# A change to a kernel

A Trainium2 kernel in raw Bass. Each change is traced through the code before it is run; then its result is given, and at the end why.

## The inputs

From the reference program:

~~~python
kernel_name = 'mk_vit_tower_d2_tok_img1024_r4_3082a7'
~~~

The reference program's inputs, by name, type and shape:

~~~text
x: float32 [64, 3, 128, 128]
L0_tok_W: float32 [768, 256]
L0_tok_b: float32 [256]
L0_attn_qkv_w: float32 [768, 256]
L0_attn_qkv_b: float32 [768]
L0_attn_r_w1: float32 [64, 256]
L0_attn_r_b1: float32 [64]
L0_attn_r_w2: float32 [16, 64]
L0_attn_r_b2: float32 [16]
L0_ffn_w_gate: float32 [8, 256]
L0_ffn_w1: float32 [8, 256, 128]
L0_ffn_w2: float32 [8, 128, 256]
L0_ffn_w3: float32 [8, 256, 128]
L0_ffn_sw1: float32 [256, 256]
L0_ffn_sw2: float32 [256, 256]
L0_ffn_sw3: float32 [256, 256]
L0_ffn_expert_bias: float32 [8]
L1_attn_W_attn: float32 [256, 768]
L1_attn_W_proj: float32 [256, 256]
L1_ffn_w_up: float32 [1024, 256]
L1_ffn_w_down: float32 [256, 1024]
~~~

## The kernel

This version passes the check below. Parts that the changes do not touch are left out, as marked.

~~~python
from contextlib import ExitStack
import numpy as np
import concourse.bass as bass
from concourse import mybir
ALU = mybir.AluOpType
ACT = mybir.ActivationFunctionType
AX = mybir.AxisListType
F32 = mybir.dt.float32
BF16 = mybir.dt.bfloat16
F16 = mybir.dt.float16
P = 128
SLOTS = 8
IMGS = 8
L = 64
TILES = 4
TOK = IMGS * L
E = 256
C = E // P
# ... lines 19 to 25 left out
FF = 1024
NF = FF // P
# ... lines 28 to 36 left out
def build(nc, x, tokW, tokb, wqkv, bqk, bv, rW1, rb1, rW2, rb2, gateW, eb, w1, w3, w2, s1, s3, s2,
          wat, wpr, wup, wdn, ident, par, sel, delta, rev64, cmask, ridx, iota64, rev8, out):
    with ExitStack() as ctx:
        def sb(name, shape, dt=F32):
            return ctx.enter_context(nc.sbuf_tensor(name, shape, dt))
        def sem(name):
            return ctx.enter_context(nc.semaphore(name))
        PS = ctx.enter_context(nc.psum_tensor("PS", [P, 8, 512], F32))
# ... lines 45 to 57 left out
        wup_s = sb("wup_s", [P, C, FF]); wdn_s = sb("wdn_s", [P, NF, E])
        ident_s = sb("ident_s", [P, P]); identb = sb("identb", [P, P], BF16); identh = sb("identh", [P, P], F16)
        par_s = sb("par_s", [P, 4])
# ... lines 61 to 67 left out
        ones = sb("ones", [P, P]); mhalf = sb("mhalf", [P, 4]); phalf = sb("phalf", [P, 4])
        H = sb("H", [P, SLOTS * TILES, E])
        work = sb("work", [P, NF, TOK])
        patch = work[:, 0:KP, :]
        st = sb("st", [P, TILES, 6]); mv = sb("mv", [P, TILES, 2])
        st2 = sb("st2", [P, TILES, 6]); mv2 = sb("mv2", [P, TILES, 2])
        ve = sb("ve", [P, TILES]); rstd = sb("rstd", [P, TILES])
        ve2 = sb("ve2", [P, TILES]); rstd2 = sb("rstd2", [P, TILES])
        xn1 = sb("xn1", [P, TILES, E]); xn2 = sb("xn2", [P, TILES, E])
# ... lines 77 to 85 left out
        cand = sb("cand", [P, L]); selk = sb("selk", [P, L]); keep = sb("keep", [P, L]); bias = sb("bias", [P, L])
        mb = sb("mb", [P, NH, L], BF16)
        mx = sb("mx", [P, 2, NH])
        Pm = sb("Pm", [P, 2, NH * L]); PT = sb("PT", [P, 2, HP, P])
        rden = sb("rden", [P, NH]); yn = sb("yn", [P, E])
# ... lines 91 to 96 stand in the diff
        lg = sb("lg", [P, SLOTS * TILES, NX])
        NT = SLOTS * TILES
        CH = 2 * NT
# ... lines 100 to 125 left out
        spare = work[:, 0:NF, :].rearrange("p (n k) t -> p n (k t)", n=2)
# ... lines 127 to 129 left out
        half_t = tokW_h[:, :, :, :].rearrange("p h k n -> p (h k n)")[:, 0:NF * E]
        wup_t, wdn_t = half_q, half_t
        wup_h = half_q.rearrange("p (c n) -> p c n", c=C)
        wdn_h = half_t.rearrange("p (f n) -> p f n", f=NF)
# ... lines 134 to 154 left out
        kB = kM[:, :, :, :].rearrange("p c e t -> p c (e t)").rearrange("p c (j e q) -> p c j e q", j=IMGS, e=2)
        F = Pm
        relu_s = (th, hs)
        lin = (u, late)
# ... lines 159 to 165 left out
        g_areas = (w3_s[:, :, :, :].rearrange("p e c h -> p (e c h)"),
                   w1_s[:, :, :, :].rearrange("p e c h -> p (e c h)")[:, 0:2 * TOK],
                   wqkv_h[:, :, :, :].rearrange("p h c n -> p (h c n)")[:, C * FF:C * FF + 2 * TOK].bitcast(F32),
                   tokW_h[:, :, :, :].rearrange("p h k n -> p (h k n)")[:, NF * E:NF * E + 2 * TOK].bitcast(F32))
        g32 = [area[:, k * TOK:(k + 1) * TOK] for area in g_areas for k in range(area.shape[1] // TOK)]
        def sems(names):
            return (sem(n) for n in names.split())
        a_mm, abs_mm, abs_ok, acc_mm, b_mm, bias_ok, Bk_mm = sems("a_mm abs_mm abs_ok acc_mm b_mm bias_ok Bk_mm")
        Bk_out, Bq_mm, Bq_out, Bs_mm, Bv_mm, Bv_out = sems("Bk_out Bq_mm Bq_out Bs_mm Bv_mm Bv_out")
        diag_ok, quad_ok = sems("diag_ok quad_ok")
        cnt_mm, cnt_ok, dn_mm, embed_mm, embed_out, f0_ok = sems("cnt_mm cnt_ok dn_mm embed_mm embed_out f0_ok")
        f2_ok, g_ok, gate_mm, gex_ok, gh_out, gl_ok = sems("f2_ok g_ok gate_mm gex_ok gh_out gl_ok")
        gl_out, gT_mm, gT_ok, h1_mm, h1_out, h2_ok, quadv_ok = sems("gl_out gT_mm gT_ok h1_mm h1_out h2_ok quadv_ok")
        h3_ok, h4_ok, h5_ok, high_w, hs_ok, hs_split, k_mm = sems("h3_ok h4_ok h5_ok high_w hs_ok hs_split k_mm")
        k_out, keep_ok, lg_ok, lin_ok, loaded_A, loaded_B = sems("k_out keep_ok lg_ok lin_ok loaded_A loaded_B")
        hs_high, linv_ok = sem("hs_high"), sem("linv_ok")
        loaded_embed, loaded_experts, loaded_wat, low_w = sems("loaded_embed loaded_experts loaded_wat low_w")
        mb_ok, msq_ok, oh_ok, ohT_mm, ohT_ok, Bk1_out = sems("mb_ok msq_ok oh_ok ohT_mm ohT_ok Bk1_out")
        p_exp, p_hi_ok, p_lo_ok, p_sub, patch_in, pr_mm = sems("p_exp p_hi_ok p_lo_ok p_sub patch_in pr_mm")
        pt_mm, pt_out, pv_mm, q_mm, q_out = sems("pt_mm pt_out pv_mm q_mm q_out")
        r4_step, r8_mm, r8_ok, racc_ok, rden_ok = sems("r4_step r8_mm r8_ok racc_ok rden_ok")
        relu_ok, rg_ok, rg_step, rl_mm, routed_step = sems("relu_ok rg_ok rg_step rl_mm routed_step")
        routed_zero, rsg1, rstd1_ok, rstd2_ok, rstd3_ok = sems("routed_zero rsg1 rstd1_ok rstd2_ok rstd3_ok")
# ... lines 189 to 194 left out
        ve1_st, ve2_mv, ve2_ok, ve2_st, ve3_mv, ve3_ok = sems("ve1_st ve2_mv ve2_ok ve2_st ve3_mv ve3_ok")
        ve3_st, ve4_mv, ve4_ok, ve4_st, wz_ok, x3T_a = sems("ve3_st ve4_mv ve4_ok ve4_st wz_ok x3T_a")
        x3T_mm, x3T_v, x4T_a, x4T_mm, x4T_v, x8_ok, xn1_ok = sems("x3T_mm x3T_v x4T_a x4T_mm x4T_v x8_ok xn1_ok")
        xn2_ok, xn3_ok, xn4_ok, xT1_a, xT1_mm, xT1_v = sems("xn2_ok xn3_ok xn4_ok xT1_a xT1_mm xT1_v")
        xT1_w, xT2_a, xT2_mm, xT2_v, Y_mm, y_out = sems("xT1_w xT2_a xT2_mm xT2_v Y_mm y_out")
# ... lines 200 to 206 stand in the diff
            return value if isinstance(value, int) else eng.to_reg(value)
        steps = {}
        def after(chain, n=1):
# ... lines 210 to 212 left out
        loads_A = [raw[1], (bqk_s, bqk), (par_s, par), (rb1_s[0:64, :], rb1), (rb1_s[64:P, :], rb1), (rW2c[0:64, :], rW2),
# ... lines 214 to 223 left out
        LAST = SLOTS - 1
        block = ctx.enter_context(nc.Block())
        @block.sync
        def _(sp):
# ... lines 228 to 252 left out
            with sp.Fori(0, SLOTS) as i:
                sp.wait_ge(h5_ok, TILES * i + TILES)
                sp.dma_start(out[i, :, :, :], H[:, bass.ds(TILES * i, TILES), :]).then_inc(stored, 16)
            sp.wait_ge(stored, 16 * SLOTS)
        @block.tensor
        def _(pe):
# ... lines 259 to 360 left out
            def scores(g, pair):
# ... lines 362 to 366 left out
                else:
                    pe.wait_ge(p_sub, TILES * g + 2)
                for t in (2 * pair, 2 * pair + 1):
                    hb = (t % 2) * 256
# ... lines 371 to 373 left out
                    image_scores(t, qT, kM, hb).then_inc(s_mm, 1)
            def weights_T(g, t, half):
                if half == 0:
                    pe.wait_ge(p_exp, TILES * g + t + 1)
                    if t == 2:
                        pe.wait_ge(p_sub, TILES * g + TILES)
# ... lines 380 to 429 left out
            def A4(g, last):
                if last:
                    pe.wait_ge(Bk_out, 2)
                    pe.wait_ge(Bk1_out, 2)
# ... lines 434 to 458 left out
            for c in range(C):
                transpose_chunk(0, c, xn1, 5 - c, xn1_ok, xT1_mm)
# ... lines 461 to 467 left out
            def slot_A(i, more):
# ... lines 469 to 471 left out
                attend_second(i, lambda c: transpose_chunk(i + 1, c, xn1, 5 - c, xn1_ok, xT1_mm))
# ... lines 473 to 490 left out
            def routed_count():
                pe.wait_ge(Bv_out, 2)
# ... lines 493 to 499 stand in the diff
                    m = pe.matmul(PS[half, 2, 0:HID], one_hot_w[:, k, :], wz_k[:, k, :],
                                  start=(k < 2), stop=(k >= RB - 2))
# ... lines 502 to 528 left out
            def B1_qk(g, before):
                pe.wait_ge(x3T_a, 2 * g + 2)
                pe.wait_ge(x3T_v, 2 * g + 2)
                for c in range(C):
                    if not first(g) and c == 1:
                        pe.wait_ge(h4_ok, 2 * g - 1)
                    proj_T(4 + c, wat_h, E + c * P, (x1_hi, x1_lo), Bk_mm)
                for c in range(C):
                    if before:
                        pe.wait_ge(h5_ok, TILES * (g - 2) + 2 * c + 2)
                    elif not first(g) and c == 0:
                        pe.wait_ge(h4_ok, 1)
                    proj_T(7 - c, wat_h, c * P, (x1_hi, x1_lo), Bq_mm)
            def B1_v(g, tiles):
                halves_ = (x1_hi, x1_lo)
                for t in tiles:
                    if t == 0:
                        pe.wait_ge(Bq_out, 2 * g + 2)
                    elif t == 2:
                        pe.wait_ge(Bk1_out, 2 * g + 2)
# ... lines 549 to 556 left out
            def B2_scores(g, t):
                if t == 0:
                    pe.wait_ge(Bk_out, 2 * g + 2)
# ... lines 560 to 567 stand in the diff
                              skip_group_check=True)
                for b in range(2):
                    for c in range(C):
                        for i in range(4):
                            at, r = t * P + b * L, slice(32 * i, 32 * i + 32)
                            m = pe.matmul(PS[:, i, hb + c * P + b * L:hb + c * P + (b + 1) * L],
                                          kB[r, c, 2 * t + b, :, :], qT[r, c, at:at + L],
                                          start=False, stop=True, tile_position=(32 * i, 0), skip_group_check=True)
                m.then_inc(Bs_mm, 1)
            def B2_values(g, pair, bank):
                for t in (2 * pair, 2 * pair + 1):
                    pe.wait_ge(f2_ok, TILES * g + t + 1)
# ... lines 580 to 588 left out
            def B2_proj(g, pair, bank):
                pe.wait_ge(yT_out, 2 * g + pair + 1)
                for t in (2 * pair, 2 * pair + 1):
# ... lines 592 to 595 left out
            def B3_up(g, nxt):
                pe.wait_ge(x4T_a, 2 * g + 2)
                pe.wait_ge(x4T_v, 2 * g + 2)
                for f in range(NF):
                    if f == 2 and nxt:
                        pe.wait_ge(Bv_out, 4 * g + 8)
                    if f >= 3:
                        pe.wait_ge(g_ok, NF * g + f - 2)
# ... lines 604 to 607 left out
            def gram(g, f):
                pe.wait_ge(gl_out, NF * g + f + 1)
# ... lines 610 to 615 left out
                if f == NF - 1:
                    m.then_inc(ss_mm, 1)
            def B3_down(g, tiles):
                for t in tiles:
                    if t == 2:
                        pe.wait_ge(msq_ok, TILES * g + TILES)
                    for k, (part, f) in enumerate((part, f) for part in (G_hi, G_lo) for f in range(NF)):
                        m = pe.matmul(PS[:, 7 - t // 2, (t % 2) * E:(t % 2 + 1) * E],
                                      part[:, f, t * P:(t + 1) * P], wdn_h[:, f, :],
                                      start=(k == 0), stop=(k == 2 * NF - 1))
                    m.then_inc(dn_mm, 1)
            def B3_down_last(g):
                for f in range(NF):
                    pe.wait_ge(gl_out, NF * g + f + 1)
                    gram(g, f)
                    for t in range(TILES):
                        for part in (G_hi, G_lo):
                            m = pe.matmul(PS[:, t, 0:E], part[:, f, t * P:(t + 1) * P], wdn_h[:, f, :],
                                          start=(f == 0 and part is G_hi), stop=(f == NF - 1 and part is G_lo))
                        if f == NF - 1:
                            m.then_inc(dn_mm, 1)
            def slot_B(g, prev, nxt, routed=None):
# ... lines 638 to 641 left out
                if prev:
                    pe.wait_ge(g_ok, NF * g)
                    for f in range(NF):
                        gram(g - 1, f)
                    B3_down(g - 1, (0, 1))
                else:
                    pe.wait_ge(Bv_out, 4 * g + 4)
                    pe.wait_ge(tab_ok, 1)
                    pe.wait_ge(tabT_ok, 2)
                    pe.wait_ge(tab_lo_ok, 1)
# ... lines 652 to 658 stand in the diff
                if prev:
                    B3_down(g - 1, (2, 3))
                if routed in ("first", "batch"):
                    routed_turn(g)
                if nxt:
                    B1_qk(g + 1, prev)
                if routed in ("batch", "last"):
                    routed_sums(g)
                if nxt:
                    pe.wait_ge(Bk_out, 2 * g + 4)
                B2_values(g, 1, 4)
                if nxt:
                    B1_v(g + 1, (0,))
                B2_proj(g, 1, 4)
                if routed in ("first", "batch"):
# ... lines 674 to 676 left out
                if nxt:
# ... lines 678 to 682 left out
                if nxt:
                    if routed in ("first", "batch"):
# ... lines 685 to 689 left out
                B3_up(g, nxt)
# ... lines 691 to 718 left out
        def _(act):
            def a_A2(g, patches=lambda: None, last_x4=lambda: None):
                for c in range(C):
                    act.wait_ge(xT1_mm, 2 * g + c + 1)
                    act.activation(x1_hi[:, c, 0:TOK], PS[:, 5 - c, :], ACT.Copy).then_inc(xT1_a, 1)
# ... lines 724 to 729 left out
                act.activation(h1T[:, :], PS[:, 4, 0:TOK // 2], ACT.Relu, bias=rb1_s[:, :], scale=1 / WS).then_inc(h1_out, 1)
                keys(g, 0)
                act.wait_ge(rl_mm, g + 1)
                act.activation(t1[:, :], PS[:, 5, 0:L], ACT.Tanh, bias=rb2h[:, :], scale=0.5).then_inc(rt1, 1)
                act.wait_ge(rsg1, g + 1)
                act.activation(t2[:, :], sg1[:, :], ACT.Tanh, scale=0.5).then_inc(rt2, 1)
# ... lines 736 to 744 left out
            def keys(g, c):
                act.wait_ge(k_mm, 2 * g + c + 1)
                for e in range(2):
                    act.activation(kM[:, c, e, :], PS[:, c, :], ACT.Identity, bias=bkp[:, c, e:e + 1],
                                   scale=par_s[:, e:e + 1]).then_inc(k_out, 1)
            def exps(g, pair):
                for t in (2 * pair, 2 * pair + 1):
                    act.wait_ge(p_sub, TILES * g + t + 1)
# ... lines 753 to 761 left out
            def x4_high(g):
                for c in range(C):
                    act.wait_ge(xT2_mm, 2 * g + c + 1)
                    act.activation(x4_hi[:, c, :], PS[:, 6 + c, :], ACT.Copy).then_inc(xT2_a, 1)
            def a_A4(g):
# ... lines 767 to 770 left out
                for c in range(C):
                    act.wait_ge(hs_ok, 2 * g + c + 1)
                    act.activation(hs_hi[:, c, :], hs[:, c * TOK:(c + 1) * TOK], ACT.Copy).then_inc(hs_high, 1)
            def high_weights(n0, n1):
                for w, hi, lo in splits[n0:n1]:
                    act.activation(hi, w, ACT.Copy, scale=WS).then_inc(high_w, 1)
            def high_patches(g):
                act.wait_ge(patch_in, 16 * g)
                act.wait_ge(embed_mm, TILES * g)
                for k in range(2):
                    ks = slice(k * KP // 2, (k + 1) * KP // 2)
                    act.activation(p_hi[:, ks, :], patch[:, ks, :], ACT.Copy).then_inc(p_hi_ok, 1)
            for p in range(PARTS):
                act.wait_ge(part_in[p], 32)
                w, hi, lo = splits[0]
                act.activation(hi[:, part_k[p], :], w[:, part_k[p], :], ACT.Copy, scale=WS).then_inc(high_w, 1)
                act.activation(p_hi[:, part_k[p], :], patch[:, part_k[p], :], ACT.Copy).then_inc(p_hi_ok, 1)
# ... lines 788 to 806 left out
            def routed_tables():
                for n in range(2):
                    act.wait_ge(tab_mm, n + 1)
                    act.activation(AC[n][:, :], PS[:, 4 + 2 * n, 0:64], ACT.Copy).then_inc(tabT_ok, 1)
                act.wait_ge(tab_t, 1)
                act.activation(tabA[:, 0, :], PS[0:64, 4, 0:P], ACT.Copy).then_inc(tab_ok, 1)
            def one_hot_turned(g):
                act.wait_ge(ohT_mm, g)
                act.activation(one_hot_T, PH[0:64, :], ACT.Copy).then_inc(ohT_ok, 1)
            def routed_tanh(g, k):
                cols = slice(k * RB * HID // 2, (k + 1) * RB * HID // 2)
                act.wait_ge(wz_ok, 2 * g - 1 + k)
                act.activation(tz[:, cols], wz[:, cols], ACT.Tanh, scale=0.5).then_inc(tz_ok, 1)
            def a_B1_x(g):
                for c in range(C):
                    act.wait_ge(x3T_mm, 2 * g + c + 1)
# ... lines 823 to 832 stand in the diff
                    act.activation(qT[:, c, :], PS[:, 7 - c, :], ACT.Copy, scale=1 / WS).then_inc(Bq_out, 1)
            def a_B1_v(g, half):
                act.wait_ge(Bv_mm, TILES * g + 2 * half + 2)
                for e in range(2):
                    r = slice(e * L, (e + 1) * L)
                    act.activation(V2[r, 2 * half:2 * half + 2, :, :, e, :].rearrange("p t b h d -> p (t b) h d"),
                                   PS[r, (7, 5)[half], :].rearrange("p (j h d) -> p j h d", j=4, d=HD),
                                   ACT.Copy, scale=1 / WS).then_inc(Bv_out, 1)
            def relus(g, t):
                hb = (t % 2) * 256
                if not (first(g) and t < 2):
                    act.wait_ge(f2_ok, TILES * g + t - 1)
                act.wait_ge(Bs_mm, TILES * g + 2 * (t // 2) + 2)
                act.activation(relu_s[t % 2][:, :], PS[:, 0:4, hb:hb + 256], ACT.Relu).then_inc(relu_ok, 1)
            def lins(g, t):
                hb = (t % 2) * 256
                act.activation(lin[t % 2][:, :], PS[:, 0:4, hb:hb + 256], ACT.Relu, scale=-0.01).then_inc(lin_ok, 1)
            def quads(g, t):
                act.wait_ge(relu_ok, TILES * g + t + 1)
                v = relu_s[t % 2][:, :]
                act.activation(v, v, ACT.Square).then_inc(quad_ok, 1)
            def g_high(g, f):
                act.wait_ge(g_ok, NF * g + f + 1)
                act.activation(G_hi[:, f, :], g32[f], ACT.Copy).then_inc(gh_out, 1)
            def a_B3(g, nxt):
                if nxt:
                    relus(g + 1, 0)
                for f in range(NF):
                    act.wait_ge(up_mm, NF * g + f + 1)
                    if f == 0 and not first(g):
                        act.wait_ge(gl_out, NF * g)
# ... lines 864 to 878 stand in the diff
                    one_hot_turned(g)
# ... lines 880 to 885 stand in the diff
                    routed_tanh(g, 0)
                a_B3_x(g)
                if nxt:
                    a_B1_v(g + 1, 1)
                if routed in ("first", "batch"):
                    routed_tanh(g, 1)
                a_B3(g, nxt)
            def a_B3_x(g):
                for c in range(C):
                    act.wait_ge(x4T_mm, 2 * g + c + 1)
                    act.activation(x4_hi[:, c, :], PS[:, 6 + c, :], ACT.Copy).then_inc(x4T_a, 1)
# ... lines 897 to 902 left out
            turns(LAST, 1)
            a_B1_x(0)
# ... lines 905 to 910 stand in the diff
            act.wait_ge(V2_zero, 1)
            a_B1_v(0, 0)
# ... lines 913 to 919 stand in the diff
            with act.Fori(2, LAST - 2) as i:
                slot_B(i, True, True, routed="batch")
            slot_B(LAST - 2, True, True, routed="last")
# ... lines 923 to 925 left out
        def _(pool):
            def p_rstd(var_ok, n, src, dst, done):
                pool.wait_ge(var_ok, n)
                pool.tensor_tensor(dst[:, :], src[:, :], mhalf[:, :], ALU.pow).then_inc(done, 1)
            def p_rstd1(g):
                for p in range(2):
                    ts = slice(2 * p, 2 * p + 2)
                    pool.wait_ge(ve1_ok, 2 * g + p + 1)
                    pool.tensor_tensor(rstd[:, ts], ve[:, ts], mhalf[:, ts], ALU.pow).then_inc(rstd1_ok, 1)
            def p_mask(g):
                pool.wait_ge(bias_ok, g + 1)
                if not first(g):
                    pool.wait_ge(s_mm, TILES * g)
                pool.tensor_tensor(mb[:, :, :], bias[:, :].unsqueeze(1).broadcast_to([P, NH, L]),
# ... lines 940 to 943 left out
            def p_bias(g):
                pool.wait_ge(xn1_ok, TILES * g + TILES)
                rows = H[:, bass.ds(TILES * g, TILES), :]
                pool.tensor_tensor(rows, rows, bv_s[:, :].unsqueeze(1).broadcast_to([P, TILES, E]), ALU.add)\
                    .then_inc(v_bias, 1)
            pool.wait_ge(loaded_A, 16 * len(loads_A))
            p_bias(0)
            p_mask(0)
            with pool.Fori(0, LAST) as i:
# ... lines 953 to 961 stand in the diff
                pool.tensor_tensor(rq[:, :, ts], vr[:, :, ts], pq[:, :, ts], ALU.pow).then_inc(rstd4_ok, 1)
            def p_rg(g):
# ... lines 964 to 973 stand in the diff
            slot_B(1, True, True, routed="first")
            with pool.Fori(2, LAST - 2) as i:
                slot_B(i, True, True, routed="batch")
            slot_B(LAST - 2, True, True, routed="last")
            slot_B(LAST - 1, True, True)
            slot_B(LAST, True, False)
            p_rg(LAST)
        @block.vector
# ... lines 982 to 988 stand in the diff
                dve.memset(Vb[e * L:(e + 1) * L, :, :, e, HD:VW], WS).then_inc(setup_v, 1)
            dve.memset(msq[:, :], 0.0).then_inc(h3_ok, 1)
            def setup_A():
# ... lines 992 to 997 left out
                for c in range(C):
                    for e in range(2):
                        dve.tensor_scalar(bkp[:, c, e:e + 1], bqk_s[:, 2 + c:3 + c], par_s[:, e:e + 1], None,
# ... lines 1001 to 1006 left out
            def setup_B():
                dve.tensor_copy(identb[:, :], ident_s[:, :]).then_inc(setup_b, 1)
                dve.tensor_copy(identh[:, :], ident_s[:, :]).then_inc(setup_b, 1)
                dve.tensor_tensor(fold[:, :], ident_s[:, 0:64], ident_s[:, 64:P], ALU.add).then_inc(setup_b, 1)
# ... lines 1011 to 1020 left out
            def stats(g, st_, mv_, ve_, in_st, in_mv, in_ve, tiles=range(TILES)):
                for t in tiles:
                    dve.bn_stats(st_[:, t, :], H[:, TILES * g + t, :]).then_inc(in_st, 1)
# ... lines 1024 to 1029 left out
                ts = slice(tiles[0], tiles[-1] + 1)
                dve.tensor_scalar(ve_[:, ts], mv_[:, ts, 1], EPS, None, ALU.add).then_inc(in_ve, 1)
# ... lines 1032 to 1035 left out
            def embed_h(g, p):
                dve.wait_ge(embed_mm, TILES * g + 2 * p + 2)
                at = TILES * g + 2 * p
                dve.scalar_tensor_tensor(out=H[:, bass.ds(at, 2), :], scalar=1 / WS,
                                         in0=PS[:, (7, 4)[p], :].rearrange("p (t n) -> p t n", t=2),
                                         in1=tokb_s[:, :].unsqueeze(1).broadcast_to([P, 2, E]),
                                         op0=ALU.mult, op1=ALU.add).then_inc(embed_out, 1)
# ... lines 1043 to 1057 left out
            def router_sigmoid(g):
                dve.wait_ge(rt1, g + 1)
                dve.tensor_scalar(sg1[:, :], t1[:, :], 0.5, 0.5, ALU.mult, ALU.add).then_inc(rsg1, 1)
            def top_keys(g, last_x4):
                dve.wait_ge(rt2, g + 1)
                dve.tensor_scalar(wk[0][:, :], t2[:, :], 0.5, 0.5, ALU.mult, ALU.add).then_inc(top_step, 1)
# ... lines 1064 to 1090 left out
                dve.scalar_tensor_tensor(out=keep[:, :], in0=left[:, :], scalar=TAKEN, in1=selk[:, :],
                                         op0=ALU.is_equal, op1=ALU.add).then_inc(keep_ok, 1)
# ... lines 1093 to 1097 left out
            def soft(g, t):
                hb = (t % 2) * 256
# ... lines 1100 to 1106 left out
                dve.tensor_tensor(Pm[:, t % 2, :].rearrange("p (i h k) -> p i h k", i=4, k=L),
                                  PS[:, 0:4, hb:hb + 256].rearrange("p i (h k) -> p i h k", k=L),
                                  mx[:, t % 2, :].rearrange("p (i h) -> p i h", i=4).unsqueeze(3)
                                  .broadcast_to([P, 4, 4, L]), ALU.subtract).then_inc(p_sub, 1)
            def attend(g, t):
                dve.wait_ge(pv_mm, 2 * (TILES * g + t + 1))
                o = PS[:, 6 + t % 2, 0:NH * VW].rearrange("p (h v) -> p h v", v=VW)
                dve.reciprocal(rden[:, :], o[:, :, HD]).then_inc(rden_ok, 1)
# ... lines 1115 to 1118 left out
                if t == 0:
                    dve.wait_ge(v_bias, g + 1)
# ... lines 1121 to 1135 left out
            def v_A4(g):
# ... lines 1137 to 1139 left out
                for c in range(C):
                    cols = slice(c * TOK, (c + 1) * TOK)
                    dve.wait_ge(th_ok, 2 * g + c + 1)
                    dve.scalar_tensor_tensor(out=u[:, cols], in0=th[:, cols], scalar=1.0, in1=PS[:, (5, 7)[c], :],
                                             op0=ALU.add, op1=ALU.mult).then_inc(u_ok, 1)
# ... lines 1145 to 1233 left out
            def expert_choice(between):
                dve.wait_ge(gex_ok, 1)
                dve.tensor_reduce(rsm["sum"][:, :], r3["ex"], AX.X, ALU.add).then_inc(routed_step, 1)
                dve.wait_ge(routed_step, after("routed"))
                dve.reciprocal(rsm["inv"][:, :], rsm["sum"][:, :]).then_inc(routed_step, 1)
# ... lines 1239 to 1241 left out
                dve.tensor_tensor(r3["s"], r3["pr"], experts(eb_s), ALU.add).then_inc(routed_step, 1)
                dve.wait_ge(routed_step, after("routed"))
                s4 = rs["s"][:, :].rearrange("p (t g x) -> p t g x", g=4, x=2)
                dve.tensor_tensor(gs[:, :, :], s4[:, :, :, 0], s4[:, :, :, 1], ALU.add).then_inc(routed_step, 1)
# ... lines 1246 to 1249 left out
                for a in range(4):
                    for b in range(a + 1, 4):
                        dve.tensor_tensor(cmp[:, :], gs[:, :, a], gs[:, :, b], ALU.is_ge).then_inc(routed_step, 1)
                        dve.wait_ge(routed_step, after("routed"))
                        dve.tensor_tensor(wins[:, :, a], wins[:, :, a], cmp[:, :], ALU.add).then_inc(routed_step, 1)
# ... lines 1255 to 1259 left out
                dve.tensor_scalar(gd[:, :, :], gk[:, :, :], -1.0, BIG, ALU.add, ALU.mult).then_inc(routed_step, 1)
                dve.wait_ge(routed_step, after("routed"))
                m4 = rs["m"][:, :].rearrange("p (t g x) -> p t g x", g=4, x=2)
                for xx in range(2):
                    dve.tensor_tensor(m4[:, :, :, xx], s4[:, :, :, xx], gk[:, :, :], ALU.mult).then_inc(routed_step, 1)
                    dve.wait_ge(routed_step, after("routed"))
                    dve.tensor_tensor(m4[:, :, :, xx], m4[:, :, :, xx], gd[:, :, :], ALU.add).then_inc(routed_step, 1)
                    dve.wait_ge(routed_step, after("routed"))
                for k, (src, oh, mxk, ck) in enumerate((("m", "oh1", "m1", "c1"), ("b", "oh2", "m2", "c2"))):
# ... lines 1269 to 1278 left out
                    if k == 0:
                        dve.scalar_tensor_tensor(out=rs["b"][:, :], in0=rs[oh][:, :], scalar=-BIG,
                                                 in1=rs["m"][:, :], op0=ALU.mult, op1=ALU.add).then_inc(routed_step, 1)
# ... lines 1282 to 1288 left out
                    dve.tensor_reduce(wt[:, cols], r3["a"], AX.X, ALU.add).then_inc(routed_step, 1)
# ... lines 1290 to 1292 left out
                dve.tensor_tensor(rs["a"][:, :], rs["oh1"][:, :], rs["oh2"][:, :], ALU.add).then_inc(routed_step, 1)
# ... lines 1294 to 1296 left out
            def row_codes():
# ... lines 1298 to 1300 left out
                for e in range(1, NX):
                    dve.tensor_tensor(off[:, e:e + 1], off[:, e:e + 1], off[:, e - 1:e], ALU.add).then_inc(routed_step, 1)
# ... lines 1303 to 1305 left out
                for e in range(1, NX - 1):
                    dve.scalar_tensor_tensor(out=gg[:, :], in0=ridx_s[:, :], scalar=off[:, e:e + 1],
                                             in1=gg[:, :], op0=ALU.is_ge, op1=ALU.add).then_inc(routed_step, 1)
                    dve.wait_ge(routed_step, after("routed"))
                dve.scalar_tensor_tensor(out=code[:, 0:CH], in0=gg[:, :], scalar=float(NX), in1=ei[:, :],
                                         op0=ALU.mult, op1=ALU.add).then_inc(routed_step, 1)
# ... lines 1312 to 1314 left out
            def one_hots(g):
                dve.tensor_tensor(one_hot, iota_s[:, :].unsqueeze(1).broadcast_to([P, RB, 64]),
                                  code[:, bass.ds(RB * g, RB)].unsqueeze(2).broadcast_to([P, RB, 64]),
                                  ALU.is_equal).then_inc(oh_ok, 1)
            def sums_in(g):
                dve.wait_ge(acc_mm, g - 1)
                dve.wait_ge(racc_ok, g - 1)
                dve.tensor_tensor(racc[:, :], racc[:, :], PS[:, 2, 0:HID], ALU.add).then_inc(racc_ok, 1)
            def weighted(k, g):
                return wt[:, bass.ds(RB * (g - 1) + k * RB // 2, RB // 2)].unsqueeze(2)\
# ... lines 1325 to 1332 left out
            def silus(g):
                for k in range(2):
                    cols = slice(k * RB * HID // 2, (k + 1) * RB * HID // 2)
                    dve.wait_ge(tz_ok, 2 * g - 1 + k)
                    dve.scalar_tensor_tensor(out=wz[:, cols], in0=tz[:, cols], scalar=1.0, in1=wz[:, cols],
                                             op0=ALU.add, op1=ALU.mult).then_inc(silu_step, 1)
            def weighted_hots(g):
                dve.wait_ge(silu_step, 2 * g - 2)
                dve.tensor_tensor(one_hot_w, one_hot, wt[:, bass.ds(RB * (g - 2), RB)].unsqueeze(2)
# ... lines 1342 to 1347 left out
            def routed_rows_in():
                dve.wait_ge(r8_mm, 1)
                dve.tensor_tensor(H[0:NX, TILES * LAST, :], H[0:NX, TILES * LAST, :], PS[0:NX, 1, 0:E], ALU.add)\
                   .then_inc(r8_ok, 1)
                dve.wait_ge(r8_ok, 1)
# ... lines 1353 to 1363 stand in the diff
                    bank = (FIRST_BANKS if first(g) else X3_BANKS)[c]
# ... lines 1365 to 1374 stand in the diff
                    dve.wait_ge(quad_ok, 2 * g + t - 1)
                dve.scalar_tensor_tensor(out=relu_s[t % 2][:, :], in0=lin[t % 2][:, :], scalar=1.0,
                                         in1=relu_s[t % 2][:, :], op0=ALU.add,
                                         op1=ALU.add).then_inc(f0_ok, 1)
                dve.wait_ge(f0_ok, TILES * g + t + 1)
                if not (first(g) and t < 2):
                    dve.wait_ge(Y_mm, TILES * g + t - 1)
                dve.scalar_tensor_tensor(out=F[:, t % 2, :], in0=lin[t % 2][:, :], scalar=1.0,
                                         in1=relu_s[t % 2][:, :], op0=ALU.is_le, op1=ALU.mult).then_inc(f2_ok, 1)
            def v_quads(g, t):
                dve.wait_ge(relu_ok, TILES * g + t + 1)
# ... lines 1386 to 1396 stand in the diff
                                  PS[:, bank, :].rearrange("p (c n) -> p c n", c=C), 1e-3, None, ALU.mult)\
                   .then_inc(yT_out, 1)
            def projected(g, pair, bank):
                dve.wait_ge(pr_mm, 2 * g + pair + 1)
                rows2 = H[:, bass.ds(TILES * g + 2 * pair, 2), :]
                dve.tensor_tensor(rows2, rows2, PS[:, bank, :].rearrange("p (t n) -> p t n", t=2), ALU.add)\
                   .then_inc(h4_ok, 1)
            def stats4(g, pair):
                tiles = range(2 * pair, 2 * pair + 2)
                ts = slice(2 * pair, 2 * pair + 2)
                count = in_reg(dve, 2 * g + pair + 1)
                dve.wait_ge(setup_v, 1)
                dve.wait_ge(h4_ok, count)
                stats(g, st2, mv2, vr[:, 0, :], ve4_st, ve4_mv, ve4_ok, tiles)
                dve.tensor_copy(vr[:, 1, ts], mv2[:, ts, 1]).then_inc(ve4_ok, 1)
            def norm4(g, pair):
# ... lines 1413 to 1427 stand in the diff
                    dve.wait_ge(x4T_a, 2 * g + c + 1)
                    dve.tensor_tensor(x4_lo[:, c, :], PS[:, 6 + c, :], x4_hi[:, c, :], ALU.subtract)\
                       .then_inc(x4T_v, 1)
            def g_parts(g, f0, f1):
                for f in range(f0, f1):
                    dve.wait_ge(gh_out, NF * g + f + 1)
                    dve.tensor_tensor(G_lo[:, f, :], g32[f], G_hi[:, f, :], ALU.subtract)\
                       .then_inc(gl_out, 1)
            def mean_squares(g):
                dve.wait_ge(diag_ok, 2)
                for t in range(TILES):
                    dve.wait_ge(ss_mm, g + 1)
                    dve.tensor_tensor_reduce(diag_out[:, t, :], PS[:, 6, t * 64:(t + 1) * 64], diag,
                                             1.0 / FF, 0.0, ALU.mult, ALU.add, msq[:, t:t + 1]).then_inc(msq_ok, 1)
            def one_over_rms(g):
                dve.wait_ge(rg_ok, g + 1)
                dve.tensor_scalar(rge[:, :], rg[:, :], 1e-8, None, ALU.add).then_inc(rg_step, 1)
                dve.wait_ge(rg_step, 2 * g + 1)
                dve.reciprocal(rgi[:, :], rge[:, :]).then_inc(rg_step, 1)
            def ffn_out(g, last=False):
                dve.wait_ge(rg_step, 2 * g + 2)
                for t in range(TILES):
                    dve.wait_ge(dn_mm, TILES * g + 2 * (t // 2) + 2)
                    at = TILES * g + t
                    rows = PS[:, t, 0:E] if last else PS[:, 7 - t // 2, (t % 2) * E:(t % 2 + 1) * E]
# ... lines 1453 to 1467 stand in the diff
                if routed == "batch":
                    dve.wait_ge(weighted_ok, g - 1)
                if routed in ("first", "batch"):
# ... lines 1471 to 1473 left out
                if nxt:
                    v_x3T(g + 1)
                if prev:
# ... lines 1477 to 1484 stand in the diff
                    sums_in(g)
                norm4(g, 0)
                projected(g, 1, 4)
                stats4(g, 1)
                if routed == "last":
                    gated_sums()
                if routed in ("first", "batch"):
                    gates_in(g, (0,))
                norm4(g, 1)
                if routed in ("first", "batch"):
                    gates_in(g, (1,))
                elif routed:
                    routed_rows_in()
                v_x4T(g)
                if routed in ("first", "batch"):
                    silus(g)
                if nxt:
# ... lines 1502 to 1512 stand in the diff
            soft(LAST, 2)
            attend(LAST, 1)
            soft(LAST, 3)
            stats3(0)
            norm3(0)
            attend(LAST, 2)
            attend(LAST, 3)
            dve.tensor_reduce(diag[:, 0:32], ident_s[:, :].rearrange("p (b j) -> p j b", j=32), AX.X, ALU.add)\
               .then_inc(diag_ok, 1)
            dve.wait_ge(diag_ok, 1)
            dve.tensor_scalar(diag[:, 32:64], diag[:, 0:32], 2.0, None, ALU.mult).then_inc(diag_ok, 1)
# ... lines 1524 to 1534 stand in the diff
            def first_polys():
                v_quads(0, 0)
# ... lines 1537 to 1545 left out
            slot_B(1, True, True, routed="first")
            with dve.Fori(2, LAST - 2) as i:
                slot_B(i, True, True, routed="batch")
            slot_B(LAST - 2, True, True, routed="last")
# ... lines 1550 to 1553 left out
            ffn_out(LAST, last=True)
# ... lines 1555 to 1608 left out
~~~

## The check

Each version is built for the chip and then run in the instruction-level simulator with its race detector on. The run must end, and the outputs must be finite and agree with the reference within bounds. A version can fail by a data race, a semaphore race, a deadlock, NaN or inf, wrong values, a read of memory that it has not written, or a refusal by the build. The simulator fills memory that was never written with NaN and refuses most reads of bytes that still belong to an earlier tile. The race detector takes semaphore waits and drains, with what follows from them, as order. Queue order serves between TensorE's matmuls and transposes, except in the row-tile case below; on another engine it does not order a compute instruction's write after an earlier compute instruction's read, whatever the distance. It also counts as data races, when nothing orders them, two engines on one PSUM bank and 32-partition quadrant, reads included; two matmuls from different row tiles of one tiling mode into one bank and quadrant; and two Pool instructions in which different Q7 cores both read or both write the same 16 partitions, the cores being counted from each operand's start partition. A wait on an engine's compute instruction covers its earlier compute instructions. Most reads of SBUF or PSUM bytes last written under another tensor's name are refused, padding included.

## Change 1, to the kernel above

~~~diff
--- before.py
+++ after.py
@@ -91,6 +91,7 @@
         th = sb("th", [P, C * TOK]); u = sb("u", [P, C * TOK]); hs = sb("hs", [P, C * TOK])
         sabs = sb("sabs", [P, 2]); thr = sb("thr", [P, 2]); nthr = sb("nthr", [P, 2])
         vr = sb("vr", [P, 2, TILES]); rq = sb("rq", [P, 2, TILES]); pq = sb("pq", [P, 2, TILES])
+        nm = sb("nm", [P, TILES])
         rr = sb("rr", [P, TILES]); r4 = sb("r4", [P, TILES])
         msq = sb("msq", [P, TILES]); rg = sb("rg", [P, TILES])
         rge = sb("rge", [P, TILES]); rgi = sb("rgi", [P, TILES])
@@ -200,7 +201,7 @@
         yT_out, z_mm = sems("yT_out z_mm")
         loaded_S, sel_ok = sem("loaded_S"), sem("sel_ok")
         part_in = [sem(f"part_in{p}") for p in range(PARTS)]
-        v_bias = sem("v_bias")
+        v_bias, r3_step = sem("v_bias"), sem("r3_step")
         def first(g):
             return isinstance(g, int) and g == 0
         def in_reg(eng, value):
@@ -493,7 +494,7 @@
                 pe.wait_ge(cnt_ok, 1)
                 pe.matmul(PS[:, 7, 0:NX], ones[:, :], cnt[:, :], start=True, stop=True).then_inc(cnt_mm, 1)
             def routed_sums(g):
-                pe.wait_ge(lin_ok, 3 * g + 3)
+                pe.wait_ge(lin_ok, 2 * g + 2)
                 pe.wait_ge(weighted_ok, g - 1)
                 for k in range(RB):
                     half = slice(64 * (k % 2), 64 * (k % 2) + 64)
@@ -560,8 +561,7 @@
                     pe.wait_ge(Bk1_out, 2 * g + 2)
                     pe.wait_ge(Bq_out, 2 * g + 2)
                 elif t == 2:
-                    pe.wait_ge(lin_ok, 3 * g + 1)
-                    pe.wait_ge(linv_ok, g + 1)
+                    pe.wait_ge(linv_ok, 2 * g + 2)
                 hb = (t % 2) * 256
                 for i in range(4):
                     pe.matmul(PS[:, i, hb:hb + 256], identb[:, :], cmaskb[:, :, :], start=True, stop=False,
@@ -652,7 +652,7 @@
                     pe.wait_ge(racc_ok, 1)
                 B2_values(g, 0, 4)
                 if nxt:
-                    pe.wait_ge(lin_ok, 3 * g + 3)
+                    pe.wait_ge(lin_ok, 2 * g + 2)
                     for c in range(C):
                         transpose_chunk(g + 1, c, xn1, X3_BANKS[c], xn3_ok, x3T_mm)
                 B2_proj(g, 0, 5)
@@ -823,10 +823,16 @@
                     bank = (FIRST_BANKS if first(g) else X3_BANKS)[c]
                     act.activation(x1_hi[:, c, 0:TOK], PS[:, bank, :], ACT.Copy).then_inc(x3T_a, 1)
             def a_B1_k(g):
-                act.wait_ge(Bk_mm, 2 * g + 2)
-                for e in range(2):
-                    act.activation(kB[:, 1, :, e, :], PS[:, 5, :].rearrange("p (j q) -> p j q", q=L), ACT.Copy,
-                                   scale=par_s[:, 2 + e:3 + e]).then_inc(Bk1_out, 1)
+                for c in range(C):
+                    act.wait_ge(Bk_mm, 2 * g + c + 1)
+                    for e in range(2):
+                        act.activation(kB[:, c, :, e, :], PS[:, 4 + c, :].rearrange("p (j q) -> p j q", q=L),
+                                       ACT.Copy, scale=par_s[:, 2 + e:3 + e]).then_inc((Bk_out, Bk1_out)[c], 1)
+            def norm3(g):
+                act.wait_ge(rstd3_ok, g + 1)
+                for t in range(TILES):
+                    act.activation(xn1[:, t, :], H[:, bass.ds(TILES * g + t, 1), :].rearrange("p o n -> p (o n)"),
+                                   ACT.Identity, bias=nm[:, t:t + 1], scale=rstd[:, t:t + 1]).then_inc(xn3_ok, 1)
             def a_B1_q(g):
                 for c in range(C):
                     act.wait_ge(Bq_mm, 2 * g + c + 1)
@@ -864,15 +870,14 @@
                     act.activation(g32[f], PS[:, UP_BANKS[f % 3], :], ACT.Gelu).then_inc(g_ok, 1)
                     if f == 0 and nxt:
                         relus(g + 1, 1)
-                        lins(g + 1, 0)
                     if f > 0:
                         g_high(g, f - 1)
                 g_high(g, NF - 1)
             def slot_B(g, prev, nxt, routed=None):
                 for t in (2, 3):
                     relus(g, t)
+                    lins(g, t)
                     quads(g, t)
-                    lins(g, t)
                 if nxt:
                     a_B1_x(g + 1)
                 if routed in ("first", "batch"):
@@ -880,6 +885,8 @@
                 if nxt:
                     a_B1_k(g + 1)
                     a_B1_q(g + 1)
+                if nxt and not (isinstance(g, int) and g == LAST - 1):
+                    norm3(g + 2)
                 if nxt:
                     a_B1_v(g + 1, 0)
                 if routed in ("first", "batch"):
@@ -905,6 +912,7 @@
             a_B1_k(0)
             a_B1_q(0)
             x4_high(LAST)
+            norm3(1)
             a_A4(LAST)
             act.wait_ge(gl_ok, 1)
             act.activation(rs["ex"][:, :], rs["a"][:, :], ACT.Exp).then_inc(gex_ok, 1)
@@ -913,7 +921,6 @@
             a_B1_v(0, 1)
             relus(0, 0)
             relus(0, 1)
-            lins(0, 0)
             routed_tables()
             slot_B(0, False, True)
             slot_B(1, True, True, routed="first")
@@ -953,9 +960,20 @@
                 p_rstd1(i + 1)
                 p_rstd(ve2_ok, i + 1, ve2, rstd2, rstd2_ok)
                 p_mask(i + 1)
+                pool.wait_ge(p_sub, TILES * i + TILES + 2)
                 p_bias(i + 1)
-            p_rstd(ve3_ok, 1, ve, rstd, rstd3_ok)
+            def p_rstd3(g):
+                pool.wait_ge(ve3_ok, g + 1)
+                if not first(g):
+                    pool.wait_ge(xn3_ok, TILES * g)
+                pool.tensor_tensor(rstd[:, :], ve[:, :], mhalf[:, :], ALU.pow).then_inc(r3_step, 1)
+                pool.wait_ge(r3_step, 2 * g + 1)
+                pool.tensor_tensor(nm[:, :], mv[:, :, 0], rstd[:, :], ALU.mult).then_inc(r3_step, 1)
+                pool.wait_ge(r3_step, 2 * g + 2)
+                pool.tensor_scalar(nm[:, :], nm[:, :], -1.0, None, ALU.mult).then_inc(rstd3_ok, 1)
+            p_rstd3(0)
             p_rstd(ve2_ok, SLOTS, ve2, rstd2, rstd2_ok)
+            p_rstd3(1)
             def p_ln4(g, pair):
                 ts = slice(2 * pair, 2 * pair + 2)
                 pool.wait_ge(ve4_ok, 4 * g + 2 * pair + 2)
@@ -964,10 +982,10 @@
                 pool.wait_ge(msq_ok, TILES * g + TILES)
                 pool.tensor_tensor(rg[:, :], msq[:, :], phalf[:, :], ALU.pow).then_inc(rg_ok, 1)
             def slot_B(g, prev, nxt, routed=None):
-                if nxt:
-                    p_rstd(ve3_ok, g + 2, ve, rstd, rstd3_ok)
                 if prev:
                     p_rg(g - 1)
+                if nxt and not (isinstance(g, int) and g == LAST - 1):
+                    p_rstd3(g + 2)
                 p_ln4(g, 0)
                 p_ln4(g, 1)
             slot_B(0, False, True)
@@ -982,7 +1000,7 @@
         def _(dve):
             for buf, v in ((mhalf, -0.5), (phalf, 0.5), (ones, 1.0), (rW2_s, 0.0), (vbuf, 0.0)):
                 dve.memset(buf[:], v).then_inc(setup_v, 1)
-            for k, v in ((0, -0.5), (1, 0.5)):
+            for k, v in ((0, 0.5), (1, 0.5)):
                 dve.memset(pq[:, k, :], v).then_inc(setup_v, 1)
             dve.wait_ge(setup_v, 7)
             for e in range(2):
@@ -1353,11 +1371,6 @@
             def norm3(g):
                 dve.wait_ge(rstd3_ok, g + 1)
                 normalize(g, xn1, mv, rstd, xn3_ok)
-            def v_B1(g):
-                dve.wait_ge(Bk_mm, 2 * g + 1)
-                for e in range(2):
-                    dve.tensor_scalar(kB[:, 0, :, e, :], PS[:, 4, :].rearrange("p (j q) -> p j q", q=L),
-                                      par_s[:, 2 + e:3 + e], None, ALU.mult).then_inc(Bk_out, 1)
             def v_x3T(g):
                 for c in range(C):
                     dve.wait_ge(x3T_a, 2 * g + c + 1)
@@ -1365,10 +1378,10 @@
                     dve.tensor_tensor(x1_lo[:, c, 0:TOK], PS[:, bank, :], x1_hi[:, c, 0:TOK], ALU.subtract)\
                        .then_inc(x3T_v, 1)
             def poly(g, t):
-                if t == 1:
-                    dve.wait_ge(linv_ok, g + 1)
+                if t < 2:
+                    dve.wait_ge(linv_ok, 2 * g + t + 1)
                 else:
-                    dve.wait_ge(lin_ok, 3 * g + max(t, 1))
+                    dve.wait_ge(lin_ok, 2 * g + t - 1)
                 if t < 2:
                     dve.wait_ge(quadv_ok, 2 * g + t + 1)
                 else:
@@ -1386,11 +1399,13 @@
                 v = relu_s[t % 2][:, :]
                 dve.tensor_tensor(v, v, v, ALU.mult).then_inc(quadv_ok, 1)
             def v_lin(g):
-                if not first(g):
-                    dve.wait_ge(f2_ok, TILES * g)
-                dve.wait_ge(lin_ok, 3 * g + 1)
-                dve.tensor_scalar(lin[1][:, :].rearrange("p (i n) -> p i n", i=4), PS[:, 0:4, 256:512], 0.0, -0.01,
-                                  ALU.min, ALU.mult).then_inc(linv_ok, 1)
+                for t in range(2):
+                    hb = t * 256
+                    if not first(g):
+                        dve.wait_ge(f2_ok, TILES * g + t - 1)
+                    dve.wait_ge(relu_ok, TILES * g + 2)
+                    dve.tensor_scalar(lin[t][:, :].rearrange("p (i n) -> p i n", i=4), PS[:, 0:4, hb:hb + 256],
+                                      0.0, -0.01, ALU.min, ALU.mult).then_inc(linv_ok, 1)
             def turned(g, pair, bank):
                 dve.wait_ge(Y_mm, TILES * g + 2 * pair + 2)
                 dve.tensor_scalar(xT2[:, :, pair * 2 * P:(pair + 1) * 2 * P],
@@ -1413,15 +1428,12 @@
                 tiles = range(2 * pair, 2 * pair + 2)
                 ts = slice(2 * pair, 2 * pair + 2)
                 dve.wait_ge(rstd4_ok, 2 * g + pair + 1)
-                n = 8 * g + 4 * pair
-                dve.tensor_tensor(rr[:, ts], rq[:, 1, ts], rq[:, 0, ts], ALU.mult).then_inc(r4_step, 1)
+                n = 4 * g + 2 * pair
+                dve.scalar_tensor_tensor(out=rr[:, ts], in0=rq[:, 0, ts], scalar=1e-8, in1=rq[:, 1, ts], op0=ALU.mult,
+                                         op1=ALU.add).then_inc(r4_step, 1)
                 dve.wait_ge(r4_step, n + 1)
-                dve.tensor_scalar(rr[:, ts], rr[:, ts], 1e-8, None, ALU.add).then_inc(r4_step, 1)
+                dve.reciprocal(r4[:, ts], rr[:, ts]).then_inc(r4_step, 1)
                 dve.wait_ge(r4_step, n + 2)
-                dve.reciprocal(rr[:, ts], rr[:, ts]).then_inc(r4_step, 1)
-                dve.wait_ge(r4_step, n + 3)
-                dve.tensor_tensor(r4[:, ts], rr[:, ts], rq[:, 0, ts], ALU.mult).then_inc(r4_step, 1)
-                dve.wait_ge(r4_step, n + 4)
                 normalize(g, xn2, mv2, r4, xn4_ok, tiles)
             def v_x4T(g):
                 for c in range(C):
@@ -1453,15 +1465,13 @@
                     dve.scalar_tensor_tensor(out=H[:, at, :], in0=rows, scalar=rgi[:, t:t + 1], in1=H[:, at, :],
                                              op0=ALU.mult, op1=ALU.add).then_inc(h5_ok, 1)
             def stats3(g):
+                if not first(g):
+                    dve.wait_ge(rstd3_ok, g)
                 stats(g, st, mv, ve, ve3_st, ve3_mv, ve3_ok)
             def slot_B(g, prev, nxt, routed=None):
-                if nxt:
-                    stats3(g + 1)
                 if prev:
                     mean_squares(g - 1)
                 turned(g, 0, 4)
-                if nxt:
-                    norm3(g + 1)
                 if routed in ("batch", "last"):
                     weighted_hots(g)
                 projected(g, 0, 5)
@@ -1477,8 +1487,8 @@
                     ffn_out(g - 1)
                 poly(g, 2)
                 poly(g, 3)
-                if nxt:
-                    v_B1(g + 1)
+                if nxt and not (isinstance(g, int) and g == LAST - 1):
+                    stats3(g + 2)
                 stats4(g, 0)
                 turned(g, 1, 4)
                 if routed in ("batch", "last"):
@@ -1502,11 +1512,9 @@
                     v_quads(g + 1, 0)
                     v_quads(g + 1, 1)
                     v_lin(g + 1)
-                g_parts(g, 0, 4)
+                g_parts(g, 0, NF)
                 if nxt:
                     poly(g + 1, 0)
-                g_parts(g, 4, NF)
-                if nxt:
                     poly(g + 1, 1)
             setup_B()
             attend(LAST, 0)
@@ -1524,11 +1532,11 @@
             v_x3T(0)
             stats2(LAST)
             norm2(LAST)
-            v_B1(0)
             dve.memset(vbuf[:], 0.0).then_inc(V2_zero, 1)
             x2_low(LAST)
             for c in range(C):
                 dve.tensor_copy(x8[:, c, :], PS[:, 6 + c, 0:NX]).then_inc(x8_ok, 1)
+            stats3(1)
             v_A4(LAST)
             expert_logits()
             v_shared(LAST)
~~~

### Trace

**1. The diff, hunk by hunk.**
- `nm` [P, TILES] added; semaphore `r3_step` added.
- PE: `routed_sums`, `B2_scores` t == 2 and the x3 transposes get new counts on `lin_ok` and `linv_ok`.
- ACT: `a_B1_k` does both chunks of `kB` (banks 4, 5; `Bk_out`, `Bk1_out`). A new `norm3` writes `xn1` from `H`, `nm`, `rstd`.
- ACT: `lins` before `quads`; `lins(g+1, 0)` and `lins(0, 0)` gone; `norm3(g + 2)` in `slot_B`; `norm3(1)` in the setup.
- Pool: a `p_sub` wait before `p_bias`; `p_rstd3` makes `rstd` and `nm`, and runs for g + 2.
- DVE: `pq` row 0 is +0.5; `v_B1` gone; `poly`, `v_lin`, `norm4` recounted; `stats3` waits `rstd3_ok`, and moves from g + 1 at the slot's head to g + 2 after `poly(g, 3)`; `g_parts` merged.

**2. Is the new norm4 the same number?** Before, `rq[0]` was (var+eps)^-0.5 and `rq[1]` was var^0.5, giving r4 = rq0/(rq1·rq0 + 1e-8). Multiplying through by (var+eps)^0.5 gives 1/(rq1 + 1e-8·sqrt(var+eps)). The new lines compute that with `rq[0]` = sqrt(var+eps). `r4_step` rises 2 per call, and n = 4g + 2·pair matches. The memset count stays 7.

**3. lin counts.** ACT now runs `lins` for t = 2, 3 only, so `lin_ok` reaches 2g+2 after slot g. `poly` t = 2 waits 2g+1 and t = 3 waits 2g+2. `v_lin` adds two, and `poly` t < 2 waits 2g+t+1. PE rewrites columns 0:256 of banks 0–3 for t = 2 after `linv_ok` 2g+2. `v_lin` itself waited `relu_ok` 4g+2, so both ACT reads are covered. Its overwrite of `lin[t]` waits `f2_ok` 4g+t-1, the poly of t+2 in the previous slot. Counts agree for g = 0, 1 and 7. In slot 0 `lin[0]` is `u`; its other readers are partly left out.

**4. Keys on ACT.** `a_B1_k(g+1)` waits `Bk_mm` 2(g+1)+c+1. Those matmuls follow the scores of g on the PE queue, which completes matmuls in order, so reading of the old `kB` is over. `Bk_out` still gains 2 per slot; every removed `v_B1` increment is replaced.

**5. Does p_rstd3 read and overwrite safely?** g = 0: `ve3_ok` 1, then `rstd`; `r3_step` 1; `nm`; `r3_step` 2; negate; `rstd3_ok` 1. g = 1: `xn3_ok` ≥ 4 from the DVE `norm3(0)` guards `rstd`. g = 2 in slot 0: `xn3_ok` ≥ 8 from ACT's `norm3(1)`. `stats3(1)` overwrites `mv`, which the DVE's `norm3(0)` reads. Same-queue order is no cover, but `v_x3T(0)` waits `x3T_a`, reached through `xn3_ok` and the transposes, so those reads are over. `stats3(2)` waits `rstd3_ok` 2, which covers Pool's read of `mv`. All bytes of `nm` are written before use.

**6. Is xn1 overwritten too early?** ACT's `norm3(g + 2)` comes after `a_B1_x(g + 1)`, which waits `x3T_mm` 2(g+1)+c+1, so both transposes of g + 1 are complete.

**7. Can it lock up?** In slot g Pool waits `ve3_ok` g+3, given by `stats3(g + 2)`, which stands before `stats4(g, 0)` on DVE; `p_ln4` comes later on Pool. `stats3` follows `poly(g, 3)`, fed by `lins` and `quads`, ahead of `norm3` on ACT. `p_rg(g-1)` precedes `p_rstd3`, so `ffn_out(g-1)` is not blocked. Setup: `norm3(1)` needs `stats3(1)`, which follows `x2_low(LAST)`, and `x4_high(LAST)` precedes `norm3(1)`. The `p_sub` wait 4i+6 asks for `soft(i+1, 1)`, while `v_bias` is asked for by `attend(·, 0)`; the tail has `attend(LAST, 0)` before `soft(LAST, 2)`, though the loop is left out. No cycle shows.

**8. Is H final one slot earlier than before?** Every slot's norm3 now runs a slot sooner, so any write to H rows of slot g + 2 during slot g matters. One exists: `routed_rows_in` does `dve.tensor_tensor(H[0:NX, TILES * LAST, :], ...)`, with LAST = 7, so tile 28, partitions 0–7. It runs in `slot_B(LAST - 2)`, g = 5, the only slot with `routed="last"`.

Before the change, slot 5 ran `stats3(6)` and slot 6 ran `stats3(7)` and `norm3(7)`, after `routed_rows_in` with its `dve.wait_ge(r8_ok, 1)`. Now slot 5 runs `stats3(7)`: the guard excludes only g == LAST - 1 = 6.

DVE in slot 5: `poly(5,2)`, `poly(5,3)`, `stats3(7)`, `stats4(5,0)`, `turned`, `sums_in`, `norm4(5,0)`, `projected`, `stats4(5,1)`, `gated_sums`, `norm4(5,1)`, `routed_rows_in`. The statistics are therefore taken before the routed rows are added.

**9. Does anything order ACT's read against that add?** ACT's `norm3(7)` reads `H[:, 28, :]` after `rstd3_ok` 8 and raises `xn3_ok` to 32. The add waits `r8_mm` 1. DVE waits before it: `rstd4_ok` covers Pool's `p_rstd3(7)`, ahead of `p_ln4(5, ·)`, but not ACT's use of its result. `pr_mm` comes from PE, where `B1_v(6, (0,))` needs `Bq_out` 14, and ACT raises that before `norm3(7)`.

`xn3_ok` 32 is awaited by the transposes of slot 7, in PE's slot 6. The first later ACT signal is `Bv_out` from `a_B1_v(6, 0)`; PE's printed wait on it is in `B3_up`, f == 2. The r8 matmuls and PE lines 674–689 are left out, and a `Bv_out` wait there before r8 would order the pair. In the printed lines nothing does: an ACT read and a DVE write of partitions 0–7 of tile 28 are unordered.

**10. If they happened to be ordered.** `xn1` for slot 7 would still be made from rows without the routed addition, with statistics from before it, and the transposes use that `xn1`. Values would be wrong in rows 0–7 and, through keys and values, in that image.

**11. Forecast.** The stale norm for slot 7 holds on every schedule, so a pass is very unlikely. Along the printed waits ACT's `norm3(7)` and `routed_rows_in` have no order, and the detector would stop there before outputs are compared. A data race is forecast first, with wrong values next should a left-out PE wait order the two.

Verdict before the run: it fails with a data race (chance of passing: 4 in 100).

### Result

The version failed with a data race.

~~~text
RaceCondition: Single-core race (core 0)
WRITE(H) without proper synchronization with prior op READ(H) which is Activation instruction #552, but this WRITE is only synchronized with Activation instructions through #551.
Prior Instruction I-6168 : ACT Activation wait:S[rstd3_ok]>=8 out=[dt.float32@xn1_set:[[1024, 128], [1, 256]]] in=[dt.float32@H_set+7168:[[8192, 128], [1, 256]], dt.float32@nm_set:[[4, 128], [1, 1]], dt.float32@rstd_set:[[4, 128], [1, 1]], 0] func=ActivationFunctionType.Identity  update:S[xn3_ok]++1
Current Instruction I-8196 : DVE TensorTensor wait:S[r8_mm]>=1 out=[dt.float32@H_set+7168:[[8192, 8], [1, 256]]] in=[dt.float32@H_set+7168:[[8192, 8], [1, 256]], dt.float32@PS_set+512:[[4096, 8], [1, 256]]] op=AluOpType.add  update:S[r8_ok]++1
~~~

## Trying a fix

Steps 8 and 9 found this: ACT's #552, waiting `rstd3_ok` 8, is `norm3(7)` reading tile 28; DVE's I-8196 is the add in `routed_rows_in`. Slot 7's `stats3`, `p_rstd3` and `norm3` must follow `r8_ok`, so all three move to slot 6.

~~~diff
--- before.py
+++ after.py
@@ -879,4 +879,6 @@
                     lins(g, t)
                     quads(g, t)
+                if isinstance(g, int) and g == LAST - 1:
+                    norm3(LAST)
                 if nxt:
                     a_B1_x(g + 1)
@@ -886,5 +888,5 @@
                     a_B1_k(g + 1)
                     a_B1_q(g + 1)
-                if nxt and not (isinstance(g, int) and g == LAST - 1):
+                if nxt and not (isinstance(g, int) and g >= LAST - 2):
                     norm3(g + 2)
                 if nxt:
@@ -983,7 +985,9 @@
                 pool.tensor_tensor(rg[:, :], msq[:, :], phalf[:, :], ALU.pow).then_inc(rg_ok, 1)
             def slot_B(g, prev, nxt, routed=None):
+                if isinstance(g, int) and g == LAST - 1:
+                    p_rstd3(LAST)
                 if prev:
                     p_rg(g - 1)
-                if nxt and not (isinstance(g, int) and g == LAST - 1):
+                if nxt and not (isinstance(g, int) and g >= LAST - 2):
                     p_rstd3(g + 2)
                 p_ln4(g, 0)
@@ -1470,4 +1474,6 @@
                 stats(g, st, mv, ve, ve3_st, ve3_mv, ve3_ok)
             def slot_B(g, prev, nxt, routed=None):
+                if isinstance(g, int) and g == LAST - 1:
+                    stats3(LAST)
                 if prev:
                     mean_squares(g - 1)
@@ -1488,5 +1494,5 @@
                 poly(g, 2)
                 poly(g, 3)
-                if nxt and not (isinstance(g, int) and g == LAST - 1):
+                if nxt and not (isinstance(g, int) and g >= LAST - 2):
                     stats3(g + 2)
                 stats4(g, 0)
~~~

In slot 6 `stats3(7)` follows `r8_ok`, and `ve3_ok` 8 and `rstd3_ok` 8 carry that order to ACT, so the read sees the routed rows. Every count keeps its sequence, since each call is only delayed. `p_rstd3(7)` stands before `p_rg(5)` and needs only DVE's slot head and `xn3_ok` 28, so no cycle shows. The risks are a wait in a left-out line and a value fault that the race hid. Chance of passing: 84 in 100.

The patched version passed the check.

The pass confirms that slot 7's norm, taken in slot 6, is ordered after the routed add and gives right values; the patched version was not run on a chip. It cures the fault. It gives up the early norm for slot 7 alone; slots 1 to 6 keep theirs. Slot 6 is likely not the only sound place: in slot 5 `stats3(LAST)` could likely stand after `routed_rows_in()`, with Pool and ACT moved to match.

## Why change 1 failed

By the check's rule, only semaphore waits and drains, with what follows from them, order two engines. Before the change, slot 7's statistics and norm both ran on DVE in slot 6, after `routed_rows_in` had waited `r8_ok`, and no ACT `norm3` read `H`.

A chip would be harmed (not run): the overview page of the Trainium skill says engines run in parallel and synchronise only through semaphores, and by the code `stats3(7)` precedes the add, so the statistics are stale whichever access wins.

The trace in hindsight. Steps 8 and 9 decided it, with `Bq_out` 14 raised too early to cover ACT's read.

Step 8 has a false aside: "Every slot's norm3 now runs a slot sooner". Slot 0's does not; `norm3(0)` is still in the setup, and slots 1 to 7 moved.

Step 9 left open whether an unprinted PE wait before r8 orders the pair; the result settles that none does. Steps 4, 5 and 7 lean partly on left-out lines. The stale statistics of step 10 are a second fault, which the failing run stopped too early to show. The patched version removes it too, since `stats3(LAST)` comes a slot after the add.

To carry over. When a normalisation is moved a slot earlier in a pipeline, look for every write to its input rows, one-off additions in a single slot included, and check that the statistics and the read on the other engine are both ordered after it, directly or through a chain of waits.
